# A change to a kernel

A Trainium2 kernel in raw Bass. Each change is traced through the code before it is run; then its result is given, and at the end why.

## The inputs

The reference program's inputs, by name, type and shape:

~~~text
L0_attn_x: float32 [2, 1024, 128]
L0_attn_q_w: float32 [128, 128]
L0_attn_q_b: float32 [128]
L0_attn_k_w: float32 [128, 128]
L0_attn_k_b: float32 [128]
L0_attn_v_w: float32 [128, 128]
L0_attn_v_b: float32 [128]
L0_attn_out_w: float32 [128, 128]
L0_attn_out_b: float32 [128]
L0_attn_proj: float32 [32, 8]
L0_attn_gamma: float32 [128]
L0_attn_beta: float32 [128]
L0_ffn_norm_w: float32 [128]
L0_ffn_wq: float32 [128, 2048]
L0_ffn_keys: float32 [8, 32, 2, 128]
L0_ffn_expert_down: float32 [1024, 128]
L0_ffn_expert_up: float32 [1024, 128]
L1_attn_Wq: float32 [128, 128]
L1_attn_Wk: float32 [128, 128]
L1_attn_Wv: float32 [128, 128]
L1_attn_Wo: float32 [128, 128]
L1_ffn_gate_w: float32 [15, 128]
L1_ffn_fc1_w: float32 [15, 256, 128]
L1_ffn_fc1_b: float32 [15, 256]
L1_ffn_geglu_mult: float32 [15, 128]
L1_ffn_fc2_w: float32 [15, 128, 128]
L1_ffn_fc2_b: float32 [15, 128]
L1_ffn_s_fc1_w: float32 [512, 128]
L1_ffn_s_fc1_b: float32 [512]
L1_ffn_s_geglu_mult: float32 [256]
L1_ffn_s_fc2_w: float32 [128, 256]
L1_ffn_s_fc2_b: float32 [128]
L2_attn_Wq: float32 [2, 128, 128]
L2_attn_Wk: float32 [128, 128]
L2_attn_Wv: float32 [128, 128]
L2_attn_Wo: float32 [128, 256]
L2_ffn_router_weight: float32 [32, 128]
L2_ffn_e_score_bias: float32 [32]
L2_ffn_gate_up_proj: float32 [32, 128, 128]
L2_ffn_down_proj: float32 [32, 128, 64]
L2_ffn_shared_gate_w: float32 [128, 128]
L2_ffn_shared_up_w: float32 [128, 128]
L2_ffn_shared_down_w: float32 [128, 128]
L3_attn_Wq: float32 [128, 1024]
L3_attn_Wk: float32 [128, 1024]
L3_attn_Wv: float32 [128, 1024]
L3_attn_Wg: float32 [128, 1024]
L3_attn_Wa: float32 [128, 16]
L3_attn_ba: float32 [16]
L3_attn_Wo: float32 [1024, 128]
L3_attn_gn_w: float32 [1024]
L3_attn_gn_b: float32 [1024]
L3_ffn_w_gate: float32 [352, 128]
L3_ffn_w_up: float32 [352, 128]
L3_ffn_w_down: float32 [128, 352]
~~~

## The kernel

This version passes the check below. Parts that the changes do not touch are left out, as marked.

~~~python
from contextlib import ExitStack
from itertools import zip_longest
import numpy as np
import concourse.bass as bass
from concourse import mybir
FP32 = mybir.dt.float32
FP32R = mybir.dt.float32r
BF16 = mybir.dt.bfloat16
I32 = mybir.dt.int32
ALU = mybir.AluOpType
ACT = mybir.ActivationFunctionType
AX = mybir.AxisListType
P = 128
B = 2
T = 1024
NT = B * T // P
CT = T // P
GT = 4
NG = NT // GT
# ... lines 20 to 27 stand in the diff
    unit_products unit_gated unit_weighted unit_rounded unit_hidden unit_down unit_down_out unit_turned
    unit_added unit_x_high
""", """
    fv_tile fv_qk fv_biased fv_squared fv_v fv_v_out fv_maps fv_features fv_scores fv_masked fv_sums
# ... lines 32 to 59 left out
        self.sem = sem
        self.base = 1
    def at(self, n):
        return self.base + n
    def passed(self, n):
        self.base += n
class Core:
    def __init__(self, nc, ctx):
        self.nc, self.ctx = nc, ctx
# ... lines 69 to 79 left out
        self.ident = self.keep("ident", [P, P])
# ... lines 81 to 83 left out
        self.banks = ctx.enter_context(nc.psum_tensor("bank", [P, 8, 512], FP32))
        self.bank = [self.banks[:, i, :] for i in range(8)]
    def keep(self, name, shape, dt=FP32):
        return self.ctx.enter_context(self.nc.sbuf_tensor(name, shape, dt))
    def scratch(self, ctx, name, shape, dt=FP32):
        self.names += 1
        return ctx.enter_context(self.nc.sbuf_tensor(f"{name}_{self.names}", shape, dt))
    def counter(self, name):
        return self.counters[name]
# ... lines 93 to 122 left out
def norm(k, rms_eps=None, load=None, turn=True):
# ... lines 124 to 129 left out
    with ExitStack() as ctx:
# ... lines 131 to 142 left out
        def _(dve):
# ... lines 144 to 166 left out
            for t in range(NT):
                if t % GT == ACT_TILE:
                    continue
                nc.vector.tensor_scalar(k.xn[:, t, :], k.x[:, t, :], mv[:, t, 0:1], rstd[:, t:t + 1],
                                        ALU.subtract, ALU.mult).then_inc(xn_ready.sem, 1)
# ... lines 172 to 183 left out
        def _(act):
# ... lines 185 to 191 left out
            for g in range(NG if turn else 0):
                act.wait_ge(transposed.sem, transposed.at(g + 1))
                nc.scalar.copy(k.xnT[:, g * 512:(g + 1) * 512], k.bank[g][:]).then_inc(copied.sem, 1)
# ... lines 195 to 199 left out
    transposed.passed(NG * turn)
    copied.passed(NG * turn)
PK_H, PK_K, PK_TOP = 8, 32, 16
PK_E = PK_K * PK_K
# ... lines 204 to 207 left out
_at = 2 * PK_K
for _i0, _i1, _j0, _j1 in ((1, 2, 1, 8), (2, 4, 1, 5), (4, 8, 1, 3)):
    PK_RECTS.append((_i0, _i1, _j0, _j1, _at))
    _at += (_i1 - _i0) * (_j1 - _j0)
# ... lines 212 to 218 stand in the diff
        self.simw = k.scratch(ctx, "pk_simw", [P, 2 * PK_H * PK_K])
        self.down = k.scratch(ctx, "pk_down", [P, PK_E])
        self.up = k.scratch(ctx, "pk_up", [P, PK_E // P, P])
        self.pick = k.scratch(ctx, "pk_pick", [P, PK_K, PK_K], FP32R)
        loaded, folded, scaled = k.counter("loaded"), k.counter("pk_folded"), k.counter("pk_scaled")
        with ExitStack() as inner:
            wq = k.scratch(inner, "pk_wq", [P, 2 * PK_H, P])
            keys = k.scratch(inner, "pk_keys", [P, 2 * PK_H, PK_K])
            nw = k.scratch(inner, "pk_norm_w", [P, 1])
            def load(sp):
                sp.dma_start(wq[:], wqT.rearrange("(h c) d -> c h d", c=P)).then_inc(loaded.sem, 16)
                sp.dma_start(keys[:], keysT).then_inc(loaded.sem, 16)
                sp.dma_start(nw[:], norm_w).then_inc(loaded.sem, 16)
                sp.dma_start(self.down[:], downT).then_inc(loaded.sem, 16)
                sp.dma_start(self.up[:], up.rearrange("(c p) d -> p c d", p=P)).then_inc(loaded.sem, 16)
# ... lines 234 to 236 left out
            def _(pool):
                for at in range(0, P, PK_K):
                    rows = slice(at, at + PK_K)
                    own = k.ident[rows, rows].unsqueeze(1 + (at // PK_K + 1) % 2).to_broadcast([PK_K, PK_K, PK_K])
                    nc.gpsimd.tensor_tensor(self.pick[rows, :, :], own, own, ALU.mult)
            @block.tensor
            def _(pe):
                pe.wait_ge(loaded.sem, loaded.at(80))
                for h in range(2 * PK_H):
                    ins = nc.tensor.matmul(k.bank[0][:, h * PK_K:(h + 1) * PK_K], wq[:, h, :], keys[:, h, :],
# ... lines 247 to 249 left out
            def _(dve):
                dve.wait_ge(loaded.sem, loaded.at(80))
                nc.vector.tensor_scalar(self.down[:], self.down[:], nw[:, 0:1], None, ALU.mult)
                dve.wait_ge(folded.sem, folded.at(1))
                nc.vector.tensor_scalar(self.simw[:], k.bank[0][:], nw[:, 0:1], None,
                                        ALU.mult).then_inc(scaled.sem, 1)
        loaded.passed(80)
        folded.passed(1)
        scaled.passed(1)
# ... lines 259 to 548 stand in the diff
                    period(i, odd)
# ... lines 550 to 560 stand in the diff
    def __init__(self, tag, experts, top, halves, shared_units, func, biased):
        self.tag, self.experts, self.top, self.halves = tag, experts, top, halves
        self.units = experts // halves + shared_units
# ... lines 564 to 567 left out
GEGLU = Experts("geglu", experts=15, top=3, halves=1, shared_units=2, func=ACT.Gelu, biased=True)
# ... lines 569 to 573 left out
class ExpertWeights:
    def __init__(self, k, ctx, m, units_dram, gate_dram, key_bias_dram=None, down_bias_dram=None):
        s = lambda name, shape, dt=FP32: k.scratch(ctx, "units_" + name, shape, dt)
        U = m.units
        self.m, self.ready = m, False
        self.high, self.low = s("high", [P, U, 3 * P], FP32R), s("low", [P, U, 3 * P], FP32R)
        self.pick = s("pick", [P, U, P], FP32R)
# ... lines 581 to 585 left out
def prepare_experts(k, ew, x_high, x_low, comb, load_next):
    m, new = ew.m, not ew.ready
    ew.ready = True
    high, low, pick, bias, small, gate, key_bias = ew.high, ew.low, ew.pick, ew.bias, ew.small, ew.gate, ew.key_bias
    units_dram, gate_dram, key_bias_dram, down_bias_dram = ew.dram
    nc = k.nc
    E, C, U = m.experts, m.columns, m.units
# ... lines 593 to 601 left out
    with ExitStack() as ctx:
# ... lines 603 to 612 left out
        def load(sp):
            sp.dma_start(gate[:], gate_dram).then_inc(loaded.sem, 16)
            if key_bias is not None:
                sp.dma_start(key_bias[:], key_bias_dram.to_broadcast([P, E])).then_inc(loaded.sem, 16)
            if m.biased:
                sp.dma_start(down_bias[:], down_bias_dram).then_inc(loaded.sem, 16)
            for first, end, part_in in zip([0] + ends, ends, units_in):
                sp.dma_start(raw[:, first:end, :], units_dram[first:end].rearrange("u p n -> p u n")).then_inc(part_in.sem, 16)
# ... lines 621 to 644 left out
        def _(act):
            for g in range(NG):
                cols = slice(g * 512, (g + 1) * 512)
                nc.scalar.copy(x_high[:, cols], k.xnT[:, cols]).then_inc(x_rounded.sem, 1)
            def round_weights(first, end):
                for u in range(first, end if new else first):
                    act.wait_ge(part_of(u).sem, part_of(u).at(16))
                    nc.scalar.copy(high[:, u, :], raw[:, u, 0:3 * P]).then_inc(w_high.sem, 1)
# ... lines 653 to 659 left out
            for g in range(NG):
                act.wait_ge(comb_t.sem, comb_t.at(g + 1))
                nc.scalar.copy(comb[:, g * 512:(g + 1) * 512], k.bank[1 + g][:]).then_inc(comb_high.sem, 1)
        @block.vector
        def _(dve):
# ... lines 665 to 677 left out
            nc.vector.tensor_tensor(lg[:], raw_logits, over(s[:]), ALU.subtract).then_inc(shifted.sem, 1)
# ... lines 679 to 735 left out
def experts_ffn(k, ew, load_next=None):
    nc, m = k.nc, ew.m
    high, low, pick, bias, small = ew.high, ew.low, ew.pick, ew.bias, ew.small
    with ExitStack() as ctx:
        U = m.units
# ... lines 741 to 746 left out
        products, gated, weighted, rounded, hidden, down, down_out, turned, added = [k.counter(n) for n in names]
# ... lines 748 to 752 left out
        up_ps, gate_ps, comb_ps, out_ps = k.bank[0:2], k.bank[2:4], k.bank[4:6], k.bank[6:8]
        GG = 2
        SLOTS = GG * U
# ... lines 756 to 758 left out
        def before(sig, n, i, buffers=2):
            return sig.at(n - buffers + 1 if i >= buffers else n - i)
        @block.tensor
        def _(pe):
            def project_up(gg, i):
                n, u, tokens = SLOTS * gg + i, i % U, bass.ds((GG * gg + i // U) * 512, 512)
                pe.wait_ge(weighted.sem, before(weighted, n, i))
# ... lines 766 to 772 left out
            def project_down(gg, i):
                n, u, half = SLOTS * gg + i, i % U, i // U
                to = out_ps[half]
# ... lines 776 to 787 left out
            def turn(gg, half):
                pe.wait_ge(down_out.sem, down_out.at(GG * gg + half + 1))
                for j in range(GT):
                    ins = nc.tensor.transpose(out_ps[half][:, j * P:(j + 1) * P], out_t[:, j * P:(j + 1) * P], k.ident[:])
                ins.then_inc(turned.sem, 1)
# ... lines 793 to 831 left out
        def _(dve):
            def hide(gg, i):
                n = SLOTS * gg + i
                dve.wait_ge(gated.sem, gated.at(n + 1))
                if m.biased:
                    nc.vector.scalar_tensor_tensor(prod[:, i % 2, :], up_ps[i % 2][:], small[:, i % U, 0:1],
                                                   gact[:, i % 2, :], op0=ALU.add, op1=ALU.mult)
                else:
                    nc.vector.tensor_tensor(prod[:, i % 2, :], up_ps[i % 2][:], gact[:, i % 2, :], ALU.mult)
                nc.vector.drain()
                dve.wait_ge(hidden.sem, before(hidden, n, i, HB))
                if m.biased:
                    ins = nc.vector.scalar_tensor_tensor(hid[:, i % HB, :], prod[:, i % 2, :], small[:, i % U, 2:3],
                                                         comb_ps[i % 2][:], op0=ALU.mult, op1=ALU.mult)
                else:
                    ins = nc.vector.tensor_tensor(hid[:, i % HB, :], prod[:, i % 2, :], comb_ps[i % 2][:], ALU.mult)
                ins.then_inc(weighted.sem, 1)
# ... lines 849 to 868 left out
FV_ROWS = [[g * FV_V + r for g in (2 * s, 2 * s + 1) for _ in range(2) for r in range(FV_V)] for s in range(FV_SETS)]
def favor_attention(k, a):
# ... lines 871 to 878 left out
    H, D, G, V, NGR, SETS = FV_H, FV_D, FV_G, FV_V, FV_GR, FV_SETS
    after = lambda c, b: (c, 1) if b == 0 else (c + 1, 0)
    before = lambda c, b: (c, 0) if b else (c - 1, 1)
    with ExitStack() as ctx:
# ... lines 883 to 888 left out
        pair = lambda name, shape: [s(f"{name}{b}", shape) for b in range(B)]
        xt, qk, kf = pair("xt", [P, P]), pair("qk", [P, SETS, 2, P]), pair("kf", [P, NGR, P])
# ... lines 891 to 893 left out
        sums_sb = pair("sums", [P, NGR * P])
# ... lines 895 to 899 left out
        rows = ((vb, "fv_vb"), (ob, "fv_ob"), (gamma, "fv_gamma"), (beta, "fv_beta"))
# ... lines 901 to 908 left out
        bank = k.bank
# ... lines 910 to 1037 left out
        def _(act):
            def square(c, b):
                act.wait_ge(biased.sem, biased.at(B * c + b + 1))
                for r in range(V, P, 2 * V):
                    both = qk[b][r:r + V, :, :, :].rearrange("p s a n -> p (s a n)")
# ... lines 1043 to 1056 left out
            def read_sums(c, b):
                act.wait_ge(sums.sem, sums.at(B * c + b + 1))
                nc.scalar.copy(sums_sb[b][:], sum_ps[:]).then_inc(sums_out.sem, 1)
# ... lines 1060 to 1085 left out
        def _(dve):
# ... lines 1087 to 1095 left out
            def mask(c, b, i):
                dve.wait_ge(scores.sem, scores.at(2 * (B * c + b) + i + 1))
                for j in range(2):
                    ins = nc.vector.tensor_tensor(prod[b][:, 2 * i + j, :, :],
                                                  score_ps[j][:].rearrange("p (h n) -> p h n", h=G),
                                                  k.causal[:].unsqueeze(1).to_broadcast([P, G, P]), ALU.mult)
                ins.then_inc(masked.sem, 1)
# ... lines 1103 to 1106 left out
            def divide(c, b):
                dve.wait_ge(sums_tok.sem, sums_tok.at(B * c + b + 1))
                both = tok_ps[:].rearrange("p (h v) -> p h v", h=H)
# ... lines 1110 to 1179 left out
def position_attention(k, a):
    nc = k.nc
    names = ("loaded", "po_tile", "po_qkv", "po_qkv_out", "po_attn", "po_attn_t", "po_attn_t_out", "po_out", "po_added")
    loaded, tile_in, qkv, qkv_out, attn, attn_t, attn_t_out, out, added = [k.counter(n) for n in names]
    H, D = PO_H, PO_D
    with ExitStack() as ctx:
# ... lines 1186 to 1188 left out
        xt = s("xt", [P, 2, B, P])
        qk, v = s("qk", [P, 2, B, 2 * P]), s("v", [P, 2, B, P])
        prod = s("prod", [P, B, B, P])
        sim, den = s("sim", [P, B, B, H]), s("den", [P, B, H])
        part, at_tok, at_T = s("part", [P, B, P]), s("at", [P, 2, B, P]), s("at_t", [P, B, P])
# ... lines 1194 to 1199 left out
        bank = k.bank
# ... lines 1201 to 1211 left out
        def _(pe):
            def project(c, odd):
                pe.wait_ge(tile_in.sem, tile_in.at(c + 1))
                if not isinstance(c, int) or c >= 2:
                    pe.wait_ge(qkv_out.sem, qkv_out.at(c - 1))
                for b in range(B):
                    ins = nc.tensor.matmul(qkv_ps[odd][b][:, 0:3 * P], xt[:, odd, b, :], w[:], start=True, stop=True)
                ins.then_inc(qkv.sem, 1)
# ... lines 1220 to 1239 left out
        def _(act):
# ... lines 1241 to 1248 left out
            def read_turned(c):
                act.wait_ge(attn_t.sem, attn_t.at(c + 1))
                nc.scalar.copy(at_T[:].rearrange("p b d -> p (b d)"), turn_ps[:, 0:B * P]).then_inc(attn_t_out.sem, 1)
# ... lines 1252 to 1309 left out
def rope_attention(k, a):
# ... lines 1311 to 1316 left out
    H, R = RO_H, RO_H + 1
    SCALE = float(P) ** -0.5
    with ExitStack() as ctx:
# ... lines 1320 to 1325 left out
        rot, part = s("rot", [P, R, T]), s("part", [P, 2, 512])
# ... lines 1327 to 1329 left out
        sums, rec = s("sums", [P, 4, 2]), s("rec", [P, 4])
# ... lines 1331 to 1336 left out
        bank = k.bank
        U = CT * H
# ... lines 1339 to 1351 left out
        def _(pe):
            pe.wait_ge(loaded.sem, loaded.at(80))
            pe.wait_ge(set_up.sem, set_up.at(1))
            with pe.Fori(0, B) as b:
# ... lines 1356 to 1371 left out
                def score(u):
# ... lines 1373 to 1377 left out
                    for i, width in halves(qt):
                        to = bank[2 * (u % 2) + i]
# ... lines 1380 to 1387 left out
                def turn(u):
                    qt, h = divmod(u, H)
                    pe.wait_ge(exped.sem, exped.at(U * b + u + 1))
                    pe.wait_ge(low_out.sem, low_out.at(U * b + u))
                    for i, width in halves(qt):
                        if i:
                            pe.wait_ge(high_out.sem, high_out.at(HIGH * b + u - HIGH))
                        for c in range(width // P):
                            ins = nc.tensor.transpose(bank[4 + i][:, c * P:(c + 1) * P],
                                                      probs[:, u % 2, i * 512 + c * P:i * 512 + (c + 1) * P], k.ident[:])
                    ins.then_inc(probs_t.sem, 1)
# ... lines 1399 to 1584 left out
        self.up = k.scratch(ctx, "f4_up", [P, 2, F4_I])
        self.down = k.scratch(ctx, "f4_down", [P, 3, P])
        self.rows = k.scratch(ctx, "f4_rows", [P, 2, 3, P])
# ... lines 1588 to 1595 left out
        k, rows, cols, loaded = self.k, self.rows, self.cols, self.loaded
# ... lines 1597 to 1629 left out
def fp4_ffn(k, f4):
    nc = k.nc
    norm(k, turn=False)
    names = ("f4_x_rounded", "f4_x_t", "f4_x_copied", "f4_tiles", "f4_products", "f4_gated", "f4_h", "f4_h_up", "f4_h_rounded",
             "f4_h_t", "f4_h_t_out", "f4_out", "f4_added")
    (x_rounded, x_t, x_copied, tiles, products, gated, hidden, h_up, h_rounded, h_t, h_t_out, out, added) = [
        k.counter(n) for n in names]
    S = 2
# ... lines 1638 to 1643 left out
        xt = s("xt", [P, S * P])
# ... lines 1645 to 1647 left out
        bank = k.bank
        @block.gpsimd
        def _(pool):
            def take(i):
                pool.wait_ge(products.sem, products.at(i))
                nc.gpsimd.tensor_copy(xt[:], k.xnT[:, bass.ts(i, S * P)]).then_inc(tiles.sem, 1)
# ... lines 1654 to 1682 left out
            def project(i):
                pe.wait_ge(tiles.sem, tiles.at(i + 1))
                pe.wait_ge(hidden.sem, hidden.at(i))
                for j in range(S):
                    for w in range(2):
                        ins = nc.tensor.matmul(bank[2 * w + j][:, 0:F4_I], xt[:, j * P:(j + 1) * P], f4.up[:, w, :],
                                               start=True, stop=True)
                ins.then_inc(products.sem, 1)
# ... lines 1691 to 1793 left out
    nc.tensor.matmul(to, w_high, x_high, start=True, stop=False)
    nc.tensor.matmul(to, w_high, x_low, start=False, stop=False)
    return nc.tensor.matmul(to, w_low, x_high, start=False, stop=True)
def decay_gates(k, a, alpha, decay, x_parts, ident16, mask16):
    nc = k.nc
    H = DE_H
# ... lines 1800 to 1807 left out
        part = lambda i: alpha[:, i, :, :].rearrange("p t h -> p (t h)")
# ... lines 1809 to 1813 left out
        bank = k.bank
# ... lines 1815 to 1878 left out
     k_tok_out, scores, exponents, exped, weighted, state_ps, states, o_ps_ready, o_out) = [k.counter(n) for n in names]
    GROUPS = (0, 2, 1, 3)
    LAST = NG - 1
    after = lambda p, q: (p, q + 1) if q < LAST else (p + 1, 0)
    before = lambda p, q: (p, q - 1) if q else (p - 1, LAST)
# ... lines 1884 to 1901 left out
        bank = k.bank
# ... lines 1903 to 2198 left out
        bank = k.bank
# ... lines 2200 to 2317 left out
        elif 1 in stages:
# ... lines 2319 to 2371 left out
    mult = np.concatenate([f["L1_ffn_geglu_mult"], f["L1_ffn_s_geglu_mult"].reshape(2, P)])
# ... lines 2373 to 2380 left out
    up = np.concatenate([gu[:, :, 1].reshape(16, P, P), f["L2_ffn_shared_up_w"][None]])
# ... lines 2382 to 2385 left out
    rows = np.array(FV_ROWS)
# ... lines 2387 to 2431 left out
~~~

## The check

Each version is built for the chip and then run in the instruction-level simulator with its race detector on. The run must end, and the outputs must be finite and agree with the reference within bounds. A version can fail by a data race, a semaphore race, a deadlock, NaN or inf, wrong values, a read of memory that it has not written, or a refusal by the build. The simulator fills memory that was never written with NaN and refuses most reads of bytes that still belong to an earlier tile.

## Change 1, to the kernel above

~~~diff
--- before.py
+++ after.py
@@ -20,8 +20,8 @@
 LN_EPS = 1e-5
 BIG = 1e30
 STAGE_COUNTERS = ("""
-    pk_tile_in pk_sim pk_sim_out pk_sim_t pk_sim_high pk_sim_low pk_best pk_second pk_cand
-    pk_sums pk_sums_out pk_masked pk_combined pk_added_out pk_hidden pk_gelu pk_weighted
+    pk_tile_in pk_sim pk_sim_out pk_sim_t pk_sim_t_out pk_sim_high pk_sim_low pk_best pk_second pk_cand
+    pk_sums pk_sums_out pk_masked pk_paired pk_combined pk_added_out pk_hidden pk_gelu pk_weighted
     pk_product pk_product_out pk_folded pk_scaled
 """, """
     route_logits route_shifted route_exp route_comb route_comb_t route_comb_high route_cleared
@@ -212,7 +212,6 @@
 PK_CAND = _at
 PK_UNDER = 1.0 - 2.0 ** -21
 PK_PAIRS = PK_H // 2
-PK_UNITS = 2 * PK_PAIRS
 class ProductKeys:
     def __init__(self, k, ctx, x_dram, wqT, keysT, downT, up, norm_w):
         nc = k.nc
@@ -259,290 +258,341 @@
 def product_key_ffn(k, pk):
     nc = k.nc
     norm(k, RMS_EPS)
-    names = ("pk_tile_in", "pk_sim", "pk_sim_out", "pk_sim_t", "pk_sim_high", "pk_sim_low", "pk_best", "pk_second",
-             "pk_cand", "pk_sums", "pk_sums_out", "pk_masked", "pk_combined", "pk_added_out", "pk_hidden",
-             "pk_gelu", "pk_weighted", "pk_product", "pk_product_out")
-    (tile_in, sim, sim_out, sim_t, sim_high, sim_low, best_ready, second, cand_ready, sums, sums_out, masked, combined,
-     added_out, hidden, gelu, weighted, product, product_out) = [k.counter(n) for n in names]
+    names = ("pk_tile_in", "pk_sim", "pk_sim_out", "pk_sim_high", "pk_sim_low", "pk_sim_t", "pk_sim_t_out", "pk_best",
+             "pk_second", "pk_cand", "pk_sums", "pk_sums_out", "pk_masked", "pk_paired", "pk_combined", "pk_added_out",
+             "pk_hidden", "pk_gelu", "pk_weighted", "pk_product", "pk_product_out")
+    (tile_in, sim, sim_out, sim_high, sim_low, sim_t, sim_t_out, best_ready, second, cand_ready, sums, sums_out, masked,
+     paired, combined, added_out, hidden, gelu, weighted, product, product_out) = [k.counter(n) for n in names]
     NCH = PK_E // P
     HALF = PK_E // 2
-    U = PK_UNITS
+    HEADS = PK_H // 2
     with ExitStack() as ctx:
         xt = k.scratch(ctx, "pk_xt", [P, 2, P])
         sims2 = k.scratch(ctx, "pk_sims", [P, 2, PK_H, 2, PK_K])
-        sim_rows = k.scratch(ctx, "pk_sim_rows", [P, PK_PAIRS, P])
-        high2 = k.scratch(ctx, "pk_sim_high", [P, 2, PK_PAIRS, P], FP32R)
-        low2 = k.scratch(ctx, "pk_sim_low", [P, 2, PK_PAIRS, P], FP32R)
+        parts = k.scratch(ctx, "pk_sim_parts", [P, PK_H, 2, 2 * PK_K], FP32R)
+        both = k.scratch(ctx, "pk_sim_both", [P, 2, PK_H, P], FP32R)
         best = k.scratch(ctx, "pk_best", [P, PK_H, 2, PK_BEST])
-        is_best = k.scratch(ctx, "pk_is_best", [P, PK_H, PK_K])
-        others = k.scratch(ctx, "pk_others", [P, PK_H, PK_K])
+        not_best = k.scratch(ctx, "pk_not_best", [P, PK_H, PK_K])
         cand = k.scratch(ctx, "pk_cand", [P, PK_H, PK_CAND])
         cand_rest = k.scratch(ctx, "pk_cand_rest", [P, PK_H, PK_CAND])
         top = k.scratch(ctx, "pk_top", [P, PK_H, PK_TOP])
         least2 = k.scratch(ctx, "pk_least", [P, 2, PK_H])
-        sums_sb = k.scratch(ctx, "pk_sums", [P, 2, 2, HALF])
-        chosen = k.scratch(ctx, "pk_chosen", [P, 2, 2, HALF])
+        sums_sb = k.scratch(ctx, "pk_sums", [P, 2, PK_E])
+        chosen = k.scratch(ctx, "pk_chosen", [P, PK_H, PK_E])
         gelus = k.scratch(ctx, "pk_gelus", [P, 2, PK_E])
         added_sb = k.scratch(ctx, "pk_added", [P, PK_E])
         weights = k.scratch(ctx, "pk_weights", [P, PK_E])
         halved = k.scratch(ctx, "pk_halved", [P, NT, P])
         block = ctx.enter_context(nc.Block())
-        sums_ps, comb_ps, sim_ps, hid_ps = k.banks[:, 0:4, :], k.bank[4:6], k.bank[6], k.bank[7]
-        pairs_of = lambda e: slice(e * HALF, (e + 1) * HALF)
+        sums_ps, comb_ps, low_ps, high_ps = k.banks[:, 0:4, :], k.bank[4:6], k.bank[6], k.bank[7]
+        half_of = lambda e: slice(e * HALF, (e + 1) * HALF)
+        since = lambda i, n: not isinstance(i, int) or i >= n
         @block.gpsimd
         def _(pool):
             def take(i, odd):
-                pool.wait_ge(hidden.sem, hidden.at(2 * i - 2 if not isinstance(i, int) or i >= 2 else 0))
+                if since(i, 2):
+                    pool.wait_ge(hidden.sem, hidden.at(2 * i - 2))
                 nc.gpsimd.tensor_copy(xt[:, odd, :], k.xnT[:, bass.ts(i, P)]).then_inc(tile_in.sem, 1)
+            def split_low(i, odd):
+                pool.wait_ge(sim_high.sem, sim_high.at(i + 1))
+                nc.gpsimd.tensor_tensor(parts[:, :, 1, :], sims2[:, odd].rearrange("p h a k -> p h (a k)"),
+                                        parts[:, :, 0, :].bitcast(FP32), ALU.subtract).then_inc(sim_low.sem, 1)
             def add_candidates(i, odd):
                 sims = sims2[:, odd]
                 pool.wait_ge(best_ready.sem, best_ready.at(i + 1))
-                pool.wait_ge(sim_out.sem, sim_out.at(i + 1))
                 nc.gpsimd.tensor_tensor(cand[:, :, 0:PK_K], sims[:, :, 0, :],
                                         best[:, :, 1, 0:1].to_broadcast([P, PK_H, PK_K]), ALU.add)
+                nc.gpsimd.tensor_tensor(cand[:, :, PK_K:2 * PK_K], sims[:, :, 1, :],
+                                        best[:, :, 0, 0:1].to_broadcast([P, PK_H, PK_K]), ALU.add)
                 for i0, i1, j0, j1, at in PK_RECTS:
                     m, n = i1 - i0, j1 - j0
                     nc.gpsimd.tensor_tensor(
                         cand[:, :, at:at + m * n].rearrange("p h (i j) -> p h i j", i=m),
                         best[:, :, 0, i0:i1].unsqueeze(3).to_broadcast([P, PK_H, m, n]),
                         best[:, :, 1, j0:j1].unsqueeze(2).to_broadcast([P, PK_H, m, n]), ALU.add)
+                nc.gpsimd.drain()
                 pool.wait_ge(second.sem, second.at(i + 1))
-                nc.gpsimd.tensor_tensor(cand[:, :, PK_K:2 * PK_K], others[:],
-                                        best[:, :, 0, 0:1].to_broadcast([P, PK_H, PK_K]),
-                                        ALU.add).then_inc(cand_ready.sem, 1)
-            def split_low(i, odd):
-                pool.wait_ge(sim_high.sem, sim_high.at(i + 1))
-                nc.gpsimd.tensor_tensor(low2[:, odd, :, :], sim_rows[:], high2[:, odd, :, :].bitcast(FP32),
-                                        ALU.subtract).then_inc(sim_low.sem, 1)
-            def weight(i, odd, e):
-                half = pairs_of(e)
-                pool.wait_ge(added_out.sem, added_out.at(2 * i + e + 1))
-                pool.wait_ge(gelu.sem, gelu.at(2 * i + e + 1))
+                nc.gpsimd.tensor_tensor(cand[:, :, PK_K:2 * PK_K], cand[:, :, PK_K:2 * PK_K], not_best[:],
+                                        ALU.mult).then_inc(cand_ready.sem, 1)
+            def pair(i, c):
+                pool.wait_ge(masked.sem, masked.at(PK_H * i + 2 * c + 2))
+                nc.gpsimd.tensor_tensor(chosen[:, 2 * c, :], chosen[:, 2 * c, :], chosen[:, 2 * c + 1, :],
+                                        ALU.add).then_inc(paired.sem, 1)
+            def weight(i, odd):
+                pool.wait_ge(added_out.sem, added_out.at(i + 1))
+                pool.wait_ge(gelu.sem, gelu.at(2 * i + 2))
                 pool.wait_ge(product.sem, product.at(i))
-                nc.gpsimd.tensor_tensor(weights[:, half], added_sb[:, half], gelus[:, odd, half],
-                                        ALU.mult).then_inc(weighted.sem, 1)
-            def period(i, odd, first=False, last=False):
+                nc.gpsimd.tensor_tensor(weights[:], added_sb[:], gelus[:, odd, :], ALU.mult).then_inc(weighted.sem, 1)
+            def period(i, odd, first=False, last=False, ahead=True):
+                pair(i, 0)
                 if not last:
                     add_candidates(i + 1, 1 - odd)
                 if not first:
-                    weight(i - 1, 1 - odd, 1)
-                if not last:
-                    split_low(i + 1, 1 - odd)
-                weight(i, odd, 0)
+                    weight(i - 1, 1 - odd)
+                if ahead:
+                    take(i + 2, odd)
+                pair(i, 1)
+                pair(i, 2)
+                if ahead:
+                    split_low(i + 2, odd)
             take(0, 0)
             take(1, 1)
+            split_low(0, 0)
             add_candidates(0, 0)
-            split_low(0, 0)
+            split_low(1, 1)
             period(0, 0, first=True)
-            with pool.Fori(0, NT // 2 - 1) as j:
+            with pool.Fori(0, NT // 2 - 2) as j:
                 for i, odd in ((2 * j + 1, 1), (2 * j + 2, 0)):
-                    take(i + 1, 1 - odd)
                     period(i, odd)
-            period(NT - 1, 1, last=True)
-            weight(NT - 1, 1, 1)
+            period(NT - 3, 1)
+            period(NT - 2, 0, ahead=False)
+            period(NT - 1, 1, last=True, ahead=False)
+            weight(NT - 1, 1)
         @block.tensor
         def _(pe):
             def project(i, odd):
                 pe.wait_ge(tile_in.sem, tile_in.at(i + 1))
-                pe.wait_ge(sim_high.sem, sim_high.at(i))
-                nc.tensor.matmul(sim_ps, xt[:, odd, :], pk.simw[:], start=True, stop=True).then_inc(sim.sem, 1)
-            def turn(i, odd):
-                pe.wait_ge(sim_out.sem, sim_out.at(i + 1))
-                for c in range(PK_PAIRS):
-                    ins = nc.tensor.transpose(sim_ps[:, c * P:(c + 1) * P],
-                                              sims2[:, odd, 2 * c:2 * c + 2, :, :].rearrange("p h a k -> p (h a k)"),
+                if since(i, 2):
+                    pe.wait_ge(gelu.sem, gelu.at(2 * i - 2))
+                nc.tensor.matmul(high_ps, xt[:, odd, :], pk.simw[:], start=True, stop=True).then_inc(sim.sem, 1)
+            def turn(i, e):
+                to = (high_ps, low_ps)[e]
+                if e == 0:
+                    pe.wait_ge(sim_low.sem, sim_low.at(i + 1))
+                elif since(i, 2):
+                    pe.wait_ge(product_out.sem, product_out.at(i - 2))
+                for j in range(HEADS):
+                    ins = nc.tensor.transpose(to[:, j * P:(j + 1) * P],
+                                              parts[:, HEADS * e + j, :, :].rearrange("p s k -> p (s k)").bitcast(FP32),
                                               k.ident[:])
                 ins.then_inc(sim_t.sem, 1)
             def hide(i, odd, e):
-                pe.wait_ge(gelu.sem, gelu.at(2 * i + e))
-                pe.wait_ge(product_out.sem, product_out.at(i - 1 if not isinstance(i, int) or i >= 1 else 0))
+                to = (low_ps, high_ps)[e]
+                pe.wait_ge(sim_t_out.sem, sim_t_out.at(2 * NT if isinstance(i, int) and i == NT - 1 else 2 * i + 4))
                 for c in range(NCH // 2):
                     at = e * HALF + c * P
-                    ins = nc.tensor.matmul(hid_ps[:, c * P:(c + 1) * P], pk.down[:, at:at + P], xt[:, odd, :], start=True,
+                    ins = nc.tensor.matmul(to[:, c * P:(c + 1) * P], pk.down[:, at:at + P], xt[:, odd, :], start=True,
                                            stop=True)
                 ins.then_inc(hidden.sem, 1)
-            def sum_halves(i, odd, u):
-                e, c = divmod(u, PK_PAIRS)
-                n = U * i + u
-                b = u % 2
-                if u == 0:
-                    pe.wait_ge(sim_low.sem, sim_low.at(i + 1))
-                pe.wait_ge(masked.sem, masked.at(n - 1 if not isinstance(n, int) or n >= 2 else 0))
-                for part in (high2, low2):
-                    for hh in range(2):
-                        rows = slice(hh * 2 * PK_K, (hh + 1) * 2 * PK_K)
-                        ins = nc.tensor.matmul(sums_ps[:, 2 * b + hh, :], part[rows, odd, c, :],
-                                               pk.pick[rows, e * PK_K // 2:(e + 1) * PK_K // 2, :].rearrange("p i j -> p (i j)"),
-                                               start=(part is high2), stop=(part is low2))
+            def sum_halves(i, odd, h):
+                n = PK_H * i + h
+                b = h % 2
+                if h == 0:
+                    pe.wait_ge(sim_t_out.sem, sim_t_out.at(2 * i + 2))
+                if since(i, 1) or h >= 2:
+                    pe.wait_ge(masked.sem, masked.at(n - 1))
+                for e in range(2):
+                    ins = nc.tensor.matmul(sums_ps[:, 2 * b + e, :], both[:, odd, h, :],
+                                           pk.pick[:, e * PK_K // 2:(e + 1) * PK_K // 2, :].rearrange("p i j -> p (i j)"),
+                                           start=True, stop=True)
                 ins.then_inc(sums.sem, 1)
-            def combine(i, u):
-                e, c = divmod(u, PK_PAIRS)
-                b = u % 2
+            def combine(h, first=False, last=False):
+                for j in range(NCH):
+                    ins = nc.tensor.matmul(comb_ps[j // 4][:, (j % 4) * P:(j % 4 + 1) * P],
+                                           chosen[:, h, j * P:(j + 1) * P], k.ident[:],
+                                           start=(first and j % 4 == 0), stop=last, is_transpose=True,
+                                           skip_group_check=True)
+                ins.then_inc(combined.sem, 1)
+            def combine_pair(i, c):
+                pe.wait_ge(paired.sem, paired.at((PK_PAIRS - 1) * i + c + 1))
                 if c == 0:
-                    pe.wait_ge(added_out.sem, added_out.at(2 * i + e - 1 if not isinstance(i, int) or i >= 1 else 0))
-                pe.wait_ge(masked.sem, masked.at(U * i + u + 1))
-                for hh in range(2):
-                    for j in range(NCH // 2):
-                        ins = nc.tensor.matmul(comb_ps[e][:, j * P:(j + 1) * P], chosen[:, b, hh, j * P:(j + 1) * P],
-                                               k.ident[:], start=(c == 0 and hh == 0 and j == 0),
-                                               stop=(c == PK_PAIRS - 1 and hh == 1), is_transpose=True,
-                                               skip_group_check=True)
-                ins.then_inc(combined.sem, 1)
-            def multiply(i):
-                pe.wait_ge(weighted.sem, weighted.at(2 * i + 2))
-                pe.wait_ge(gelu.sem, gelu.at(2 * i + 4 if not isinstance(i, int) or i < NT - 1 else 2 * NT))
-                for c in range(NCH):
-                    ins = nc.tensor.matmul(hid_ps[:, 0:P], weights[:, c * P:(c + 1) * P], pk.up[:, c, :],
+                    pe.wait_ge(added_out.sem, added_out.at(i))
+                combine(2 * c, first=(c == 0))
+            def combine_head(i, h):
+                pe.wait_ge(masked.sem, masked.at(PK_H * i + h + 1))
+                combine(h, last=(h == PK_H - 1))
+            def multiply(i, chunks):
+                if 0 in chunks:
+                    pe.wait_ge(weighted.sem, weighted.at(i + 1))
+                    pe.wait_ge(gelu.sem, gelu.at(2 * NT if isinstance(i, int) and i == NT - 1 else 2 * i + 3))
+                for c in chunks:
+                    ins = nc.tensor.matmul(low_ps[:, 0:P], weights[:, c * P:(c + 1) * P], pk.up[:, c, :],
                                            start=(c == 0), stop=(c == NCH - 1))
-                ins.then_inc(product.sem, 1)
-            def period(i, odd, first=False, last=False):
-                for u in range(U):
-                    if u + 2 < U:
-                        sum_halves(i, odd, u + 2)
+                if NCH - 1 in chunks:
+                    ins.then_inc(product.sem, 1)
+            def period(i, odd, first=False, last=False, ahead=True):
+                for h in range(PK_H):
+                    if h + 2 < PK_H:
+                        sum_halves(i, odd, h + 2)
                     elif not last:
-                        sum_halves(i + 1, 1 - odd, u + 2 - U)
-                    combine(i, u)
-                    if u == 0 and not last:
-                        project(i + 1, 1 - odd)
-                    if u == 2 and not last:
-                        turn(i + 1, 1 - odd)
-                    if u == 3 and not first:
-                        multiply(i - 1)
-                    if u == 4 and not last:
-                        hide(i + 1, 1 - odd, 0)
-                    if u == 6 and not last:
-                        hide(i + 1, 1 - odd, 1)
+                        sum_halves(i + 1, 1 - odd, h + 2 - PK_H)
+                    if h == 0:
+                        if not first:
+                            combine_pair(i - 1, 2)
+                        if not last:
+                            turn(i + 1, 0)
+                    if h == 1:
+                        if not first:
+                            combine_head(i - 1, PK_H - 1)
+                        if not last:
+                            turn(i + 1, 1)
+                    if h == 2:
+                        hide(i, odd, 0)
+                    if h == 3:
+                        hide(i, odd, 1)
+                    if h == 4:
+                        combine_pair(i, 0)
+                    if h == 5:
+                        if not first:
+                            multiply(i - 1, (0, 1))
+                        if ahead:
+                            project(i + 2, odd)
+                    if h == 6:
+                        combine_pair(i, 1)
+                        if not first:
+                            multiply(i - 1, (2, 3, 4))
+                    if h == 7:
+                        combine_head(i, PK_H - 2)
+                        if not first:
+                            multiply(i - 1, (5, 6, 7))
             project(0, 0)
             turn(0, 0)
-            hide(0, 0, 0)
-            hide(0, 0, 1)
+            turn(0, 1)
+            pe.wait_ge(sim_t_out.sem, sim_t_out.at(1))
+            project(1, 1)
             sum_halves(0, 0, 0)
             sum_halves(0, 0, 1)
             period(0, 0, first=True)
-            with pe.Fori(0, NT // 2 - 1) as j:
+            with pe.Fori(0, NT // 2 - 2) as j:
                 for i, odd in ((2 * j + 1, 1), (2 * j + 2, 0)):
                     period(i, odd)
-            period(NT - 1, 1, last=True)
-            multiply(NT - 1)
+            period(NT - 3, 1)
+            period(NT - 2, 0, ahead=False)
+            period(NT - 1, 1, last=True, ahead=False)
+            combine_pair(NT - 1, 2)
+            combine_head(NT - 1, PK_H - 1)
+            multiply(NT - 1, range(NCH))
         @block.scalar
         def _(act):
             def read_sims(i, odd):
                 act.wait_ge(sim.sem, sim.at(i + 1))
-                nc.scalar.copy(sims2[:, odd].rearrange("p h a k -> p (h a k)"), sim_ps).then_inc(sim_out.sem, 1)
-            def read_turned(i, odd):
-                act.wait_ge(sim_t.sem, sim_t.at(i + 1))
-                act.wait_ge(sim_low.sem, sim_low.at(i))
-                nc.scalar.copy(high2[:, odd, :, :].rearrange("p c n -> p (c n)"), sim_ps)
-                nc.scalar.copy(sim_rows[:].rearrange("p c n -> p (c n)"), sim_ps).then_inc(sim_high.sem, 1)
+                nc.scalar.copy(sims2[:, odd].rearrange("p h a k -> p (h a k)"), high_ps).then_inc(sim_out.sem, 1)
+                nc.scalar.copy(parts[:, :, 0, :], high_ps.rearrange("p (h n) -> p h n", h=PK_H)).then_inc(sim_high.sem, 1)
+            def read_turned(i, odd, e):
+                act.wait_ge(sim_t.sem, sim_t.at(2 * i + e + 1))
+                nc.scalar.copy(both[:, odd, HEADS * e:HEADS * (e + 1), :].rearrange("p h n -> p (h n)"),
+                               (high_ps, low_ps)[e]).then_inc(sim_t_out.sem, 1)
             def read_hidden(i, odd, e):
                 act.wait_ge(hidden.sem, hidden.at(2 * i + e + 1))
-                act.wait_ge(weighted.sem, weighted.at(2 * i + e - 3 if not isinstance(i, int) or i >= 2 else 0))
-                nc.scalar.activation(gelus[:, odd, pairs_of(e)], hid_ps, ACT.Gelu).then_inc(gelu.sem, 1)
-            def read_sums(i, u):
-                b = u % 2
-                act.wait_ge(sums.sem, sums.at(U * i + u + 1))
-                nc.scalar.copy(sums_sb[:, b, :, :], sums_ps[:, 2 * b:2 * b + 2, :]).then_inc(sums_out.sem, 1)
-            def read_added(i, e):
-                act.wait_ge(combined.sem, combined.at(U * i + (e + 1) * PK_PAIRS))
-                act.wait_ge(weighted.sem, weighted.at(2 * i + e - 1 if not isinstance(i, int) or i >= 1 else 0))
-                nc.scalar.copy(added_sb[:, pairs_of(e)], comb_ps[e]).then_inc(added_out.sem, 1)
+                nc.scalar.activation(gelus[:, odd, half_of(e)], (low_ps, high_ps)[e], ACT.Gelu).then_inc(gelu.sem, 1)
+            def read_sums(i, h):
+                b = h % 2
+                act.wait_ge(sums.sem, sums.at(PK_H * i + h + 1))
+                nc.scalar.copy(sums_sb[:, b, :].rearrange("p (e n) -> p e n", e=2),
+                               sums_ps[:, 2 * b:2 * b + 2, :]).then_inc(sums_out.sem, 1)
+            def read_added(i):
+                act.wait_ge(combined.sem, combined.at((PK_PAIRS + 1) * (i + 1)))
+                act.wait_ge(weighted.sem, weighted.at(i))
+                nc.scalar.copy(added_sb[:].rearrange("p (e n) -> p e n", e=2),
+                               k.banks[:, 4:6, :]).then_inc(added_out.sem, 1)
             def read_product(i):
                 act.wait_ge(product.sem, product.at(i + 1))
-                nc.scalar.mul(halved[:, i, :], hid_ps[:, 0:P], 0.5).then_inc(product_out.sem, 1)
-            def period(i, odd, first=False, last=False):
-                for u in range(U):
-                    read_sums(i, u)
-                    if u == 0 and not first:
-                        read_added(i - 1, 1)
-                    if u == 1 and not last:
-                        read_sims(i + 1, 1 - odd)
-                    if u == 3 and not last:
-                        read_turned(i + 1, 1 - odd)
-                    if u == 4 and not first:
-                        read_product(i - 1)
-                    if u == 5:
-                        read_added(i, 0)
-                    if u == 6 and not last:
-                        read_hidden(i + 1, 1 - odd, 0)
-                    if u == 7 and not last:
-                        read_hidden(i + 1, 1 - odd, 1)
+                nc.scalar.mul(halved[:, i, :], low_ps[:, 0:P], 0.5).then_inc(product_out.sem, 1)
+            def period(i, odd, first=False, second_tile=False, last=False, ahead=True):
+                for h in range(PK_H):
+                    if h + 2 < PK_H:
+                        read_sums(i, h + 2)
+                    elif not last:
+                        read_sums(i + 1, h + 2 - PK_H)
+                    if h == 0 and not first and not second_tile:
+                        read_product(i - 2)
+                    if h == 1 and not last:
+                        read_turned(i + 1, 1 - odd, 0)
+                    if h == 2:
+                        if not last:
+                            read_turned(i + 1, 1 - odd, 1)
+                        if not first:
+                            read_added(i - 1)
+                    if h == 3:
+                        read_hidden(i, odd, 0)
+                    if h == 4:
+                        read_hidden(i, odd, 1)
+                    if h == 6 and ahead:
+                        read_sims(i + 2, odd)
             read_sims(0, 0)
-            read_turned(0, 0)
-            read_hidden(0, 0, 0)
-            read_hidden(0, 0, 1)
+            read_turned(0, 0, 0)
+            read_turned(0, 0, 1)
+            read_sims(1, 1)
+            read_sums(0, 0)
+            read_sums(0, 1)
             period(0, 0, first=True)
-            with act.Fori(0, NT // 2 - 1) as j:
-                for i, odd in ((2 * j + 1, 1), (2 * j + 2, 0)):
+            period(1, 1, second_tile=True)
+            with act.Fori(0, NT // 2 - 2) as j:
+                for i, odd in ((2 * j + 2, 0), (2 * j + 3, 1)):
                     period(i, odd)
-            period(NT - 1, 1, last=True)
-            read_added(NT - 1, 1)
+            period(NT - 2, 0, ahead=False)
+            period(NT - 1, 1, last=True, ahead=False)
+            read_product(NT - 2)
+            read_added(NT - 1)
             read_product(NT - 1)
         @block.vector
         def _(dve):
-            def find_best(i, odd):
-                dve.wait_ge(sim_out.sem, sim_out.at(i + 1))
-                nc.vector.memset(least2[:, odd, :], 0.0)
-                for h in range(PK_H):
+            LOWER, UPPER = range(HEADS), range(HEADS, PK_H)
+            def find_best(i, odd, heads):
+                if 0 in heads:
+                    dve.wait_ge(sim_out.sem, sim_out.at(i + 1))
+                    nc.vector.memset(least2[:, odd, :], 0.0)
+                for h in heads:
                     for a in range(2):
                         ins = nc.vector.max(best[:, h, a, :], sims2[:, odd, h, a, :])
-                ins.then_inc(best_ready.sem, 1)
-            def leave_best_out(i, odd):
-                keys = sims2[:, odd, :, 1, :]
+                if PK_H - 1 in heads:
+                    ins.then_inc(best_ready.sem, 1)
+            def find_not_best(i, odd):
                 nc.vector.drain()
-                nc.vector.tensor_tensor(is_best[:], keys, best[:, :, 1, 0:1].to_broadcast([P, PK_H, PK_K]), ALU.is_equal)
-                nc.vector.drain()
-                nc.vector.scalar_tensor_tensor(others[:], is_best[:], -BIG, keys, op0=ALU.mult,
-                                               op1=ALU.add).then_inc(second.sem, 1)
+                nc.vector.tensor_tensor(not_best[:], sims2[:, odd, :, 1, :],
+                                        best[:, :, 1, 0:1].to_broadcast([P, PK_H, PK_K]),
+                                        ALU.not_equal).then_inc(second.sem, 1)
             def find_top(i):
                 dve.wait_ge(cand_ready.sem, cand_ready.at(i + 1))
                 nc.vector.memset(top[:, 0, 8:16], 0.0)
                 for h in range(PK_H):
                     nc.vector.max(top[:, h, 0:8], cand[:, h, :])
-            def leave_top_out():
                 nc.vector.drain()
-                for h in range(PK_H):
+            def leave_top_out(heads):
+                for h in heads:
                     nc.vector.match_replace(cand_rest[:, h, :], top[:, h, 0:8], cand[:, h, :], NEG)
-            def find_rest():
+            def find_rest(odd):
                 nc.vector.drain()
                 for h in range(PK_H):
                     nc.vector.max(top[:, h, 8:16], cand_rest[:, h, :])
-            def set_least(odd):
                 nc.vector.drain()
                 nc.vector.tensor_scalar(least2[:, odd, :], top[:, :, PK_TOP - 1], 0.0, PK_UNDER, ALU.max, ALU.mult)
                 nc.vector.drain()
-            def mask(i, odd, u):
-                e, c = divmod(u, PK_PAIRS)
-                n = U * i + u
-                b = u % 2
+            def mask(i, odd, h):
+                n = PK_H * i + h
+                b = h % 2
+                if since(i, 1) and h in (0, 2, 4, 7):
+                    dve.wait_ge(combined.sem, combined.at((PK_PAIRS + 1) * (i - 1) + {0: 1, 2: 2, 4: 4, 7: 5}[h]))
                 dve.wait_ge(sums_out.sem, sums_out.at(n + 1))
-                dve.wait_ge(combined.sem, combined.at(n - 1 if not isinstance(n, int) or n >= 2 else 0))
-                for hh in range(2):
-                    h = 2 * c + hh
-                    ins = nc.vector.scalar_tensor_tensor(chosen[:, b, hh, :], sums_ps[:, 2 * b + hh, :],
-                                                         least2[:, odd, h:h + 1], sums_sb[:, b, hh, :],
-                                                         op0=ALU.is_ge, op1=ALU.mult)
-                ins.then_inc(masked.sem, 1)
+                nc.vector.scalar_tensor_tensor(chosen[:, h, :].rearrange("p (e n) -> p e n", e=2),
+                                               sums_ps[:, 2 * b:2 * b + 2, :], least2[:, odd, h:h + 1],
+                                               sums_sb[:, b, :].rearrange("p (e n) -> p e n", e=2),
+                                               op0=ALU.is_ge, op1=ALU.mult).then_inc(masked.sem, 1)
             def period(i, odd, last=False):
-                for u in range(U):
-                    mask(i, odd, u)
-                    if u == 2 and not last:
-                        find_best(i + 1, 1 - odd)
-                    if u == 3 and not last:
-                        leave_best_out(i + 1, 1 - odd)
-                    if u == 4 and not last:
+                for h in range(PK_H):
+                    mask(i, odd, h)
+                    if last:
+                        continue
+                    if h == 0:
+                        find_best(i + 1, 1 - odd, LOWER)
+                    if h == 1:
+                        find_best(i + 1, 1 - odd, UPPER)
+                        find_not_best(i + 1, 1 - odd)
+                    if h == 4:
                         find_top(i + 1)
-                    if u == 5 and not last:
-                        leave_top_out()
-                    if u == 6 and not last:
-                        find_rest()
-                    if u == 7 and not last:
-                        set_least(1 - odd)
-            find_best(0, 0)
-            leave_best_out(0, 0)
+                    if h == 5:
+                        leave_top_out(LOWER)
+                    if h == 6:
+                        leave_top_out(UPPER)
+                    if h == 7:
+                        find_rest(1 - odd)
+            find_best(0, 0, LOWER)
+            find_best(0, 0, UPPER)
+            find_not_best(0, 0)
             find_top(0)
-            leave_top_out()
-            find_rest()
-            set_least(0)
+            leave_top_out(LOWER)
+            leave_top_out(UPPER)
+            find_rest(0)
             period(0, 0)
             with dve.Fori(0, NT // 2 - 1) as j:
                 for i, odd in ((2 * j + 1, 1), (2 * j + 2, 0)):
@@ -550,11 +600,14 @@
             period(NT - 1, 1, last=True)
             dve.wait_ge(product_out.sem, product_out.at(NT))
             nc.vector.tensor_tensor(k.x[:], k.x[:], halved[:], ALU.add)
-    for s in (tile_in, sim, sim_out, sim_t, sim_high, sim_low, best_ready, second, cand_ready, product, product_out):
+    for s in (tile_in, sim, sim_out, sim_high, sim_low, best_ready, second, cand_ready, added_out, weighted, product,
+              product_out):
         s.passed(NT)
-    for s in (sums, sums_out, masked, combined):
-        s.passed(NT * U)
-    for s in (added_out, hidden, gelu, weighted):
+    for s in (sums, sums_out, masked):
+        s.passed(NT * PK_H)
+    paired.passed(NT * (PK_PAIRS - 1))
+    combined.passed(NT * (PK_PAIRS + 1))
+    for s in (sim_t, sim_t_out, hidden, gelu):
         s.passed(2 * NT)
 PART = P // 2
 class Experts:
~~~

### Trace

1. Hunks in order.
 - The counter list gains `pk_sim_t_out` and `pk_paired`.
 - `PK_UNITS` goes.
 - `product_key_ffn` is rewritten. `parts`, `both` and `not_best` replace `sim_rows`, `high2`, `low2`, `is_best` and `others`, and `chosen` becomes `[P, 8, 1024]`. Bank 6 is `low_ps`, bank 7 is `high_ps`, 0-3 stay sums and 4-5 comb.
 - Gpsimd gains `pair`, PE a new order with a split `multiply`, ACT looks ahead, and DVE masks per head.
 - The closing `passed` counts change.

2. Counts, NT = 16. `sim_t`, `sim_t_out`, `hidden` and `gelu` rise twice a tile, matching `s.passed(2 * NT)`. `paired` rises 3 times (PK_PAIRS - 1). `combined` rises for pairs 0, 1, head 6, pair 2, head 7: 5 = PK_PAIRS + 1. `sums`, `sums_out` and `masked` rise 8, the other twelve once. All 21 unpacked names get a `passed`, and the names tuple has the unpacking's order. Each semaphore is raised by one engine.

3. Loop coverage. PE and gpsimd run 0, then `Fori(0, 6)` gives 1..12, then 13, 14, 15. ACT runs 0, 1, then 2..13, 14, 15. DVE runs 0, 1..14, 15. `project`, `take`, `split_low` and `read_sims` for i+2 run through period 13 and so reach tile 15. `read_product(i - 2)` covers 0..13 in periods 2..15, and 14 and 15 follow. Nothing is missing or doubled.

4. Bank 7: is each write behind the last read? Order is `project(i)`, `turn(i,0)`, `hide(i-1,1)`, `project(i+1)`. `turn(i,0)` waits `sim_low.at(i + 1)`, raised after `sim_high`, the second ACT copy. `hide(i,1)` waits `sim_t_out` at 2i+4, both turns of tile i+1 read (tile 15 uses 32). `project(i+2)` waits `gelu` at 2i+2. `project(1)` has its own wait `sim_t_out.at(1)`. Every transition has a wait.

5. Bank 6: order in period i is `turn(i+1,1)`, `hide(i,0)`, `multiply(i-1)`. The turn waits `product_out.at(i-1)`, tiles 0..i-2 read, and the last product written is i-2. `turn(1,1)` has no wait of its own, but `sum_halves(0,0,0)` earlier on PE waits `sim_t_out.at(2)`. For `turn(2,1)` the count is 0, and the earlier reader is `read_hidden(0,0)`; `project(2)` in period 0 waited `gelu` 2. `multiply(i-1)` waits `gelu` 2i+1, half 0 of tile i read.

6. Does the final `multiply(15)` overrun product 14? It waits `weighted` 16, which waits `added_out` 16. ACT runs `read_product(NT - 2)` before `read_added(NT - 1)`, and the Trainium skill's PSUM page calls ScalarE's queue strict FIFO. Ordered through that chain.

7. The product group stays open across `project` and `combine`. Those write banks 7 and 4-5, and `sum_halves` writes 0-3. The Trainium skill's PSUM page says `first_mm` clears only the bank written, so bank 6 keeps its bits.

8. Comb banks. `start=(first and j % 4 == 0)` clears each of banks 4 and 5 once, at pair 0; later chunks overwrite and later heads add. Heads 0-5 arrive as three pairs, 6 and 7 singly, so all eight are summed. Pair 0 waits `added_out.at(i)`.

9. `chosen` reuse. Mask heads 0, 2, 4, 7 wait combined +1, +2, +4, +5 of the previous tile. Head 1's reader is `pair(i-1,0)`, which precedes the first combine; heads 3 and 5 likewise; head 6 was combine 3 < 4. The in-place gpsimd add waits `masked` 8i+2c+2 and the combine waits `paired`. Both directions hold.

10. Sums banks 0-3 and `sums_sb`. `sum_halves` n waits `masked.at(n - 1)`, so masks 0..n-2 are complete. Mask n-2 waited `sums_out`, so ACT had finished too. ACT's next write of the same `sums_sb` slot waits `sums` n+1, behind that masked wait.

11. SBUF slots.
 - `parts`: `read_sims(i+2)` waits `sim`, whose matmul follows both turns of i+1; MATMULs complete in order by the Trainium skill's TensorE page. `split_low` follows `sim_high`.
 - `sims2`: `read_sims(i+2)` follows `read_sums(i+1,0)`, which needs `masked` 8i+7; DVE passed `cand_ready` for tile i before that.
 - `both`: the rewritten slot was read by PE before the turn.
 - `xt`: `take(i)` waits hidden 2i-2.
 - `gelus`: `read_hidden(i)` follows `read_added(i-1)`, waiting `weighted` i-1.
 - `weights`: waits `product.at(i)`. `added_sb`: waits `weighted.at(i)`.
 - `cand`: `pair(i,0)` waits `masked` 8i+2, past DVE's match_replace of tile i. `best` and `not_best` are rewritten after `cand_ready`.
 The dropped `sim_out` wait in `add_candidates` is carried by `best_ready`.

12. Deadlock, middle period i. PE at h0 needs `paired` 3i, gpsimd period i-1's end, whose `take(i+1)` needs hidden 2i from PE h3 of period i-1. ACT h2 reads sum 4 before the turned half; PE issues `sum_halves(i,4)` before `hide(i,0)`, needing only mask 2. Mask 5 sits behind `find_top(i+1)`, which needs gpsimd's `add_candidates(i+1)`, itself behind only `pair(i,0)` and DVE's early work. `weight(i-1)` needs `added_out` i from ACT h2, after head 7 at PE h1. `project(i+2)` at h5 needs `take(i+2)` after that weight, and `gelu` 2i+2 from ACT h4. ACT h6 then reads it. No ring appears.

13. Prologue. `split_low(0)` frees `turn(0,·)`, ACT copies, `project(1)` goes, `read_sims(1)` frees `split_low(1)`. `add_candidates(0)` in between needs only DVE. The last period has no ahead work, and its waits reach exactly 2·NT.

14. Values. Pick rows 0-31 select i, 32-63 select j, 64-127 repeat them. The transposed rows are high a=0, high a=1, low a=0, low a=1, so one K=128 pass gives the old two-pass sum, with similar rounding against the `PK_UNDER` slack. Does zeroing the duplicate instead of -1e30 disturb the threshold? A zero enters the top 16 only if the 16th value is not positive, and `ALU.max` with 0.0 then gives 0 both ways. Harmless.

15. Same-engine reads on DVE: the `best`, `top`, `cand_rest` and `least2` chains each have `nc.vector.drain()` between. Gpsimd drains before rereading `cand`. Gpsimd touches no PSUM; the mask has one PSUM input. The FP32R operands come from ACT or gpsimd writes, as before.

16. Space. Removed 2048+8192+2048+8192 = 20480 bytes, added 4096+8192+1024+32768 = 46080: growth 25600. The printed buffers of this stage are far below 208 KiB, but what else is live then is left out. So is how counters map to semaphores.

17. Weighing: no fault followed from the printed lines. The riskiest access is the bank 6 reuse by `turn(i+1,1)` and the last `multiply`, closed by `product_out.at(i - 1)` and by `weighted.at(i + 1)`. Unseen space and the numeric bound remain as residual risk; a pass is expected.

Verdict before the run: it passes the check (chance of passing: 80 in 100).

### Result

The version failed with a data race.

~~~text
PsumBankConflict: PSUM bank conflict (core 0): PE WRITE(bank) and the earlier Activation READ(bank) both use PSUM bank 6, partitions 0-31, and nothing orders them: the earlier instruction is Activation instruction #255 and engine PE is only synchronized with Activation instructions through #254.
Prior Instruction I-1522 : ACT Activation wait:S[pk_product__or__fv_attn_t_out__or__dh_k_tok]>=15 out=[dt.float32@pk_halved_29_set+1664:[[2048, 128], [1, 128]]] in=[dt.float32@bank_set+3072:[[4096, 128], [1, 128]], 0, 0.5, 0] func=ActivationFunctionType.Identity  update:S[pk_product_out__or__fv_out__or__dh_k_tok_out]++1
Current Instruction I-1172 :  PE Matmult wait:S[pk_sim_t_out__or__route_comb_t__or__fv_v__or__po_attn_t__or__ro_v_out__or__f4_products__or__dg_alpha]>=33 out=[dt.float32@bank_set+3072:[[4096, 128], [1, 128]]] in=[dt.float32@pk_xt_14_set+128:[[256, 128], [1, 128]], dt.float32@pk_down_2_set:[[1024, 128], [1, 128]]] start_tensor_calc=True stop_tensor_calc=True tile_size=(128, 128) tile_position=(0, 0) 
~~~

## Trying a fix

PE's wait for 33 is `sim_t_out.at(2 * NT)` with base 1, and `pk_xt` is read at offset 128, slot 1, so the write is `hide(15, 1, 0)` to bank 6. Activation's instruction #255 is `read_product(13)`: `halved` offset 1664 is 13 * 128. Before tile 15, `turn(i + 1, 1)` waits `product_out.at(i - 1)` and shields the following `hide(i, odd, 0)`. The last period has no such turn. `turn(15, 1)` in period 14 waits count 13, products 0 to 12; `multiply(13)` comes later. Count 32 of `sim_t_out` also predates that read. `sum_halves(15, 4)` reaches only `read_sums(15, 2)`, likely #254. The change's `2 * NT` branch exposed this. Count 14 must precede the last `hide`; period 15 alone lacks it. Bank 7 has no such hole: `sum_halves(15, 5)` reaches past `read_hidden(14, 1)`.

~~~diff
--- before.py
+++ after.py
@@ -428,4 +428,6 @@
                             turn(i + 1, 1)
                     if h == 2:
+                        if last:
+                            pe.wait_ge(product_out.sem, product_out.at(i - 1))
                         hide(i, odd, 0)
                     if h == 3:
~~~

Count 14 of `product_out` is raised by `read_product(13)` itself, so bank 6 is free before `hide(15, 1, 0)`. No ring follows: ACT needs only `sums` of head 2 and product 14, both issued by PE earlier. No counter or buffer changes. The final `multiply` calls have their own waits on `gelu` and `weighted`. What remains is the untested tail and the numeric bound, so a pass is likely. Chance of passing: 87 in 100.

The patched version passed the check.

The run confirms the added wait: a cure that adds only needed order and gives up no part of the change; the version was not run on a chip. "The change's `2 * NT` branch exposed this" is false: dropping the product wait of `hide` did. "Before tile 15" is too wide: `turn(1, 1)` skips its `product_out` wait, harmlessly. The wait could also stand inside `hide`. In "product 14" the number must be read as a count: `read_product(13)` waits for count 14 of `product`, which `multiply(13)` raises in period 14, while `multiply(14)` is issued only after both `hide` calls of period 15.

## Why change 1 failed

The Trainium skill's PSUM page gives the rule: two engines that access one bank and quadrant at once collide, and hardware does not arbitrate. Before the change, `hide` carried its own wait `product_out.at(i - 1)`, which covers products 0 to i-2, on the last tile too. A chip has the same missing order and would be harmed if the two accesses overlapped or the write came first; how often that would happen was not measured.

The trace in hindsight. Step 5 failed. It wrote "The turn waits `product_out.at(i-1)`" and let that wait cover `hide(i,0)` in every period. The printed `if h == 1:` block guards the turn with `if not last:`, so walking bank 6 through period 15 would have left `hide(15,0)` without any `product_out` wait. The patched version supplies it there.

Of the last period's waits, step 13 checked only that they "reach exactly 2·NT"; that count concerns turned reads and, in the final `multiply`, Gelu reads, not the product read. Step 17 then named bank 6 as the riskiest access and closed it with `product_out.at(i - 1)`, the wait absent on that trip. Step 6 tested the neighbouring product 14 and holds.

Step 4's "Every transition has a wait" has a similar gap. In period 15 `hide(15, 1)` follows `hide(14, 1)` on bank 7, and its `sim_t_out` wait does not cover `read_hidden(14, 1)`. Other waits order that pair: `combine_head(14, 7)` waits for 120 masks, and the last of them needs `read_sums(14, 7)`, which ACT runs after that read.

The removed waits were not listed either, apart from the `sim_out` wait in step 11. A list would have shown the `product_out` wait that `hide` lost. The totals of steps 2 and 16 stand.

To carry over. When a pipelining change removes a buffer's own wait and relies on one inside a neighbouring step, trace every period in which a guard, such as `not last`, can drop that step and its wait together.
